# A change to a kernel

A Trainium2 kernel in raw Bass. Each change is traced through the code before it is run; then its result is given, and at the end why.

## The inputs

The reference program's inputs, by name, type and shape:

~~~text
L0_attn_x: float32 [4, 2048, 512]
L0_attn_input_weights: float32 [512, 512]
L0_attn_xis: float32 [512]
L0_attn_proj_matrix: float32 [512, 512]
L0_ffn_router_w: float32 [512, 64]
L0_ffn_gate_w: float32 [64, 512, 256]
L0_ffn_up_w: float32 [64, 512, 256]
L0_ffn_down_w: float32 [64, 256, 512]
L0_ffn_shared_gate_w: float32 [512, 256]
L0_ffn_shared_up_w: float32 [512, 256]
L0_ffn_shared_down_w: float32 [256, 512]
~~~

## The kernel

This version passes the check below. Parts that the changes do not touch are left out, as marked.

~~~python
from contextlib import ExitStack
import concourse.bass as bass
from concourse import mybir
ALU = mybir.AluOpType
ACT = mybir.ActivationFunctionType
F32 = mybir.dt.float32
F32R = mybir.dt.float32r
BF16 = mybir.dt.bfloat16
I32 = mybir.dt.int32
U32 = mybir.dt.uint32
AX_X = mybir.AxisListType.X
P = 128
H = 512
HB = H // P
TOKENS = 8192
GROUP = 512
J = GROUP // P
GROUPS = TOKENS // GROUP
E = 64
# ... lines 20 to 23 left out
CAP = 256
CB = CAP // P
I = 256
# ... lines 27 to 33 left out
GU = 2 * HB * I
DN = IB * H
OUTSIDE = 2 * SLOTS
SCATTER = 16 * J * K
class Turn:
# ... lines 39 to 42 left out
    def next(self):
        return Turn(self.i, 1, self.odd) if self.b == 0 else Turn(self.i + 1, 0, 1 - self.odd)
    def prev(self):
        return Turn(self.i, 0, self.odd) if self.b == 1 else Turn(self.i - 1, 1, 1 - self.odd)
def turn(n):
    return Turn(n // 2, n % 2, n // 2 % 2)
def four(i, k):
    return Turn(i + k // 2, k % 2, 1 - k // 2)
def at_least(eng, sem, value):
    if not (isinstance(value, int) and value <= 0):
        eng.wait_ge(sem, value)
def build(nc, x, iw, xis, proj, router_w, gate_w, up_w, down_w, sgate_w, sup_w, sdown_w, out):
    with ExitStack() as ctx:
# ... lines 56 to 65 left out
        before = sb("before", [P, P], BF16)
# ... lines 67 to 72 left out
        proj_hi = sb("proj_hi", [P, HB, H], F32R)
        proj_lo = sb("proj_lo", [P, HB, H], F32R)
        wt_hi = sb("wt_hi", [P, HB, H], F32R)
        wt_lo = sb("wt_lo", [P, HB, H], F32R)
        sgu_hi = sb("sgu_hi", [P, GU], F32R)
# ... lines 78 to 82 left out
        ab = sb("ab", [P, HB])
        ab2 = sb("ab2", [P, HB])
# ... lines 85 to 88 left out
        xbuf = [sb(f"xbuf{b}", [P, J, H]) for b in range(2)]
        xn = sb("xn", [P, J, H])
        xt_hi = [sb(f"xt_hi{b}", [P, HB, GROUP], F32R) for b in range(2)]
        xt_lo = [sb(f"xt_lo{b}", [P, HB, GROUP], F32R) for b in range(2)]
# ... lines 93 to 104 left out
        norm3 = sb("norm3", [P, J, 3])
        norm_row = [sb(f"norm_row{b}", [3, GROUP], F32R) for b in range(2)]
        feat = sb("feat", [P, 2, GROUP])
        feat_hi = sb("feat_hi", [P, HB, GROUP], F32R)
        feat_lo = sb("feat_lo", [P, HB, GROUP], F32R)
# ... lines 110 to 126 left out
        chosen = sb("chosen", [P, J, E], BF16)
# ... lines 128 to 135 left out
        raw = [sb(f"raw{b}", [P, GU + DN]) for b in range(2)]
# ... lines 137 to 143 left out
        iw_raw = raw[1][:, 0:HB * H].rearrange("p (c d) -> p c d", c=HB)
# ... lines 145 to 153 left out
        ptr = ps("ptr", [P, 2, 512])
        pmm2 = ps("pmm", [P, 2, 512])
        pout2 = ps("pout", [P, 2, 512])
        pmm = [pmm2[:, b, :] for b in range(2)]
        pout = [pout2[:, b, :] for b in range(2)]
        plog = ps("plog", [P, 512])
        ppos = ps("ppos", [P, 512])
# ... lines 161 to 167 left out
        proj_loaded = sem("proj_loaded")
        iw_loaded = sem("iw_loaded")
# ... lines 170 to 172 left out
        proj_scaled = sem("proj_scaled")
# ... lines 174 to 177 left out
        ab2_made = sem("ab2_made")
        router_hi_made = sem("router_hi_made")
        router_made = sem("router_made")
        shared_hi_made = sem("shared_hi_made")
        shared_lo_made = sem("shared_lo_made")
        vec_step = sem("vec_step")
        x_loaded = [sem(f"x_loaded{b}") for b in range(2)]
        moments_made = sem("moments_made")
        xn_made = sem("xn_made")
        norm3_made = sem("norm3_made")
        xn_stored = sem("xn_stored")
        w_made = sem("w_made")
        w_stored = sem("w_stored")
        turned = sem("turned")
        xt_hi_made = sem("xt_hi_made")
        xt_lo_made = sem("xt_lo_made")
        norm_row_made = sem("norm_row_made")
        dot_done = sem("dot_done")
        exp_done = sem("exp_done")
# ... lines 197 to 211 left out
        expn_made = sem("expn_made")
        chosen_made = sem("chosen_made")
        pos_done = sem("pos_done")
        slots_made = sem("slots_made")
# ... lines 216 to 219 left out
        gu_loaded = [sem(f"gu_loaded{b}") for b in range(2)]
# ... lines 221 to 246 left out
        def _(sp):
            def load_x(g):
                sp.dma_start(xbuf[g.b][:], x_groups[g.n]).then_inc(x_loaded[g.b], 16)
            def load_gate_up(b, gate, up):
                sp.dma_start(raw[b][:, 0:GU // 2].rearrange("p (c i) -> p c i", c=HB),
                             gate.rearrange("(c p) i -> p c i", p=P)).then_inc(gu_loaded[b], 16)
                sp.dma_start(raw[b][:, GU // 2:GU].rearrange("p (c i) -> p c i", c=HB),
                             up.rearrange("(c p) i -> p c i", p=P)).then_inc(gu_loaded[b], 16)
# ... lines 255 to 257 left out
            def store_xn(g):
                sp.wait_ge(xn_made, g.n + 1)
                sp.dma_start(rows_groups[g.n][:, :, 0:H], xn[:]).then_inc(xn_stored, 16)
            def store_w(g):
                sp.wait_ge(w_made, g.n + 1)
                sp.dma_start(rows_groups[g.n][:, :, H:ROW], weight[:]).then_inc(w_stored, 16)
            def load_residual(g):
                for a in range(2):
                    at_least(sp, out_stored[a], 16 * g.n)
                    sp.dma_start(outs[a][:], x_halves[g.n, a]).then_inc(residual_loaded[a], 16)
            def store_out(g, a):
                sp.wait_ge(out_free, 2 + J * g.n + 2 * a + 2)
                sp.dma_start(out_halves[g.n, a], outs[a][:]).then_inc(out_stored[a], 16)
            def group(g, load=True, last=False):
                load_residual(g)
                if load:
                    load_x(Turn(g.i + 1, g.b))
                if not last:
                    store_xn(g.next())
                store_out(g, 0)
                if not last:
                    store_w(g.next())
# ... lines 280 to 287 stand in the diff
            sp.wait_ge(consts_made, 1)
            sp.dma_start(slot_token.rearrange("(e s) o -> e (s o)", s=CAP), no_token).then_inc(table_made, 16)
            for c in range(SPARE // P):
                at = slice(TOKENS + c * P, TOKENS + (c + 1) * P)
                sp.dma_start(rows[at, :], zeros).then_inc(table_made, 16)
# ... lines 293 to 307 stand in the diff
                for b in range(2):
                    group(Turn(i, b))
            group(turn(GROUPS - 2), load=False)
            load_residual(turn(GROUPS - 1))
            for b in range(2):
                sp.wait_ge(scattered[b], SCATTER * GROUPS // 2)
            sp.dma_start(slot_rows, slot_token.rearrange("(q p) o -> q (p o)", p=P)).then_inc(
                slot_rows_loaded, 16)
            for a in range(2):
                store_out(turn(GROUPS - 1), a)
            def refill(e):
                b = e.b
                sp.wait_ge(egu_hi_made, e.n - 1)
                sp.wait_ge(egu_lo_made, e.n - 1)
                load_gate_up(b, gate_w[e.n], up_w[e.n])
                sp.wait_ge(edn_hi_made, e.n - 1)
                sp.wait_ge(edn_lo_made, e.n - 1)
# ... lines 325 to 329 left out
        def _(act):
            copy = ACT.Copy
            def features(s, r, hi, scale=None):
                act.wait_ge(dot_done, HB * s + r + 1)
                at_least(act, feat_lo_made, HB * s + r - 1)
                act.activation(feat[:, r % 2], pmm[r % 2], ACT.Exp).then_inc(exp_done, 1)
                act.wait_ge(exp_done, HB * s + r + 1)
                if scale is None:
                    act.activation(hi[:, r, :], feat[:, r % 2], copy).then_inc(feat_hi_made, 1)
                else:
                    act.activation(hi[:, r, :], feat[:, r % 2], copy, scale=scale).then_inc(feat_hi_made, 1)
            def hidden(g, i):
                act.wait_ge(gate_done, IB * g.n + i + 1)
                at_least(act, hid_made, IB * g.n + i)
                act.activation(gate_t[:], pmm[0], ACT.Tanh, scale=0.5).then_inc(tanh_done, 1)
            def hidden_hi(g, i):
                act.wait_ge(hid_made, IB * g.n + i + 1)
                act.activation(shid_hi[:, i, :], hid[:], copy).then_inc(hid_hi_made, 1)
            def copy_logits(g):
                act.wait_ge(logits_t_done, g.n + 1)
                at_least(act, chosen_made, g.n)
                act.activation(logits_t, plog[:], copy).then_inc(logits_t_made, 1)
            def exp_logits(g):
                act.wait_ge(logits_done, g.n + 1)
                act.activation(expn[:].rearrange("p j e -> p (j e)"), plog[:, 0:J * E], ACT.Exp,
                               scale=-1.0).then_inc(expn_made, 1)
            def hi_half(n, half, dst, psum=ptr):
                act.wait_ge(turned, 2 * n + half + 1)
                act.activation(dst[:, 2 * half:2 * half + 2, :], psum[:], copy).then_inc(xt_hi_made, 1)
            def hi_norm(g):
                act.activation(norm_row[g.b][:], ppos[0:3, :], copy).then_inc(norm_row_made, 1)
            def group(g, last=False):
                nxt = g.next()
                for r in range(HB):
                    features(1 + g.n, r, feat_hi)
                if not last:
                    hi_half(nxt.n + 2, 0, xt_hi[nxt.b])
                hidden(g, 0)
                if not last:
                    hi_half(nxt.n + 2, 1, xt_hi[nxt.b])
                    hi_norm(nxt)
                hidden_hi(g, 0)
                if not last:
                    copy_logits(nxt)
                if not last:
                    exp_logits(nxt)
                hidden(g, 1)
                hidden_hi(g, 1)
# ... lines 378 to 413 stand in the diff
            group(turn(1))
            with act.Fori(1, GROUPS // 2 - 1) as i:
                for b in range(2):
                    group(Turn(i, b))
            group(turn(GROUPS - 2))
            group(turn(GROUPS - 1), last=True)
            def gate_up_hi(e):
                act.wait_ge(gu_loaded[e.b], 32 * (e.i + (2 if e.b == 0 else 1)))
                act.activation(egu_hi[e.b], raw[e.b][:, 0:GU], copy).then_inc(egu_hi_made, 1)
            def down_hi(e):
                act.wait_ge(dn_loaded[e.b], 16 * (e.i + (2 if e.b == 0 else 1)))
                act.activation(edn_hi[e.b], raw[e.b][:, GU:], copy).then_inc(edn_hi_made, 1)
            def e_turned_hi(e):
                act.wait_ge(e_turned, e.n + 1)
                act.activation(xt_hi[e.b][:, :, 0:CAP], ptr_e, copy).then_inc(e_xt_hi_made, 1)
# ... lines 429 to 432 left out
            def e_hidden_hi(e):
                act.wait_ge(e_hid_made, e.n + 1)
                act.activation(hid_hi[:, e.b].rearrange("p a b -> p (a b)"), hid[:], copy).then_inc(
                    e_hid_hi_made, 1)
            def e_out(e):
                act.wait_ge(slot_w_made, e.n + 1)
                at_least(act, added, 16 * CB * (e.n - 1))
                for c in range(CB):
                    act.wait_ge(down_done, CB * e.n + c + 1)
                    act.activation(outs[e.b][:, c], pout[c], copy, scale=slot_w[e.q][:, c:c + 1]).then_inc(
# ... lines 443 to 469 left out
        def _(dve):
            steps = [0]
            def step(ins, base=0, apart=False):
                ins.then_inc(vec_step, 1)
                steps[0] += 1
                dve.wait_ge(vec_step, base + steps[0])
                if apart:
                    dve.memset(wait_carrier[:], 0.0)
            def split_norm(norm, base=0):
                step(dve.tensor_copy(norm_r[:], norm[:]), base)
                dve.tensor_copy(norm3[:, :, 0:2], norm_r[:].bitcast(F32).unsqueeze(2).to_broadcast([P, J, 2]))
                dve.tensor_tensor(norm3[:, :, 2], norm[:], norm_r[:].bitcast(F32), ALU.subtract).then_inc(
                    norm3_made, 1)
            def lo_half(n, half, hi, lo, psum=ptr):
                dve.wait_ge(xt_hi_made, 2 * n + half + 1)
                at = slice(2 * half, 2 * half + 2)
                dve.tensor_tensor(lo[:, at, :], psum[:], hi[:, at, :].bitcast(F32), ALU.subtract).then_inc(
                    xt_lo_made, 1)
            def features_lo(s, r, hi, lo, scale=1.0):
                dve.wait_ge(feat_hi_made, HB * s + r + 1)
                if isinstance(scale, float):
                    ins = dve.tensor_tensor(lo[:, r, :], feat[:, r % 2], hi[:, r, :].bitcast(F32), ALU.subtract)
                else:
                    ins = dve.scalar_tensor_tensor(out=lo[:, r, :], in0=feat[:, r % 2], scalar=scale,
                                                   in1=hi[:, r, :].bitcast(F32), op0=ALU.mult,
                                                   op1=ALU.subtract)
                ins.then_inc(feat_lo_made, 1)
            def moments(g):
                dve.wait_ge(x_loaded[g.b], 16 * (g.i + 1))
                for j in range(J):
                    ins = dve.bn_stats(stats[:, j, :], xbuf[g.b][:, j, :])
                ins.then_inc(moments_made, 1)
            def deviations(g, base):
                dve.wait_ge(moments_made, g.n + 1)
                dve.memset(wait_carrier[:], 0.0)
                for j in range(J):
                    ins = dve.bn_aggr(mean_var[:, j, :], stats[:, j, :])
                step(ins, base)
                step(dve.tensor_scalar(var_eps[:], mean_var[:, :, 1], EPS, None, ALU.add), base)
                step(dve.tensor_scalar(rstd2[:].bitcast(I32), var_eps[:].bitcast(I32), 1, None,
                                       ALU.arith_shift_right), base)
                step(dve.tensor_scalar(rstd[:].bitcast(I32), rstd2[:].bitcast(I32), -1.0,
                                       float(RSQRT_SEED), ALU.mult, ALU.add), base)
                for _ in range(3):
                    step(dve.tensor_tensor(rstd2[:], rstd[:], rstd[:], ALU.mult), base)
                    step(dve.scalar_tensor_tensor(out=rstd2[:], in0=rstd2[:], scalar=-0.5, in1=var_eps[:],
                                                  op0=ALU.mult, op1=ALU.mult), base)
# ... lines 517 to 525 stand in the diff
                ins.then_inc(xn_made, 1)
                step(dve.tensor_tensor(rstd2[:], rstd[:], rstd[:], ALU.mult), base)
                step(dve.scalar_tensor_tensor(out=norm[:], in0=mean_var[:, :, 1], scalar=float(H),
                                              in1=rstd2[:], op0=ALU.mult, op1=ALU.mult), base)
                split_norm(norm, base)
            def scores(g, base):
                dve.wait_ge(expn_made, g.n + 1)
                step(dve.tensor_scalar(expn[:], expn[:], 1.0, None, ALU.add), base)
                step(dve.reciprocal(score[:], expn[:]), base)
            def best_in_group(base):
                step(dve.tensor_reduce(gmax[:], score[:].rearrange("p j (g e) -> p (j g) e", e=EG), AX_X,
                                       ALU.max), base)
            def rank_groups(base):
                other = gmax[:].unsqueeze(2).to_broadcast([P, J, RG, RG])
                own = gmax[:].unsqueeze(3).to_broadcast([P, J, RG, RG])
                dve.tensor_tensor(beats[:, :, :, 0:RG], other, own, ALU.is_gt)
                step(dve.tensor_tensor(beats[:, :, :, RG:], other, own, ALU.is_equal), base)
                step(dve.tensor_tensor(beats[:, :, :, RG:], beats[:, :, :, RG:],
                                       lower[:].unsqueeze(1).to_broadcast([P, J, RG, RG]), ALU.mult), base)
                step(dve.tensor_reduce(rank[:], beats[:].rearrange("p j g o -> p (j g) o"), AX_X, ALU.add), base)
            def choose(g, base):
                step(dve.scalar_tensor_tensor(
                    out=masked[:].rearrange("p j (g e) -> p (j g) e", e=EG),
                    in0=rank[:].unsqueeze(2).to_broadcast([P, J * RG, EG]), scalar=float(TOP_GROUPS),
                    in1=score[:].rearrange("p j (g e) -> p (j g) e", e=EG), op0=ALU.is_lt, op1=ALU.mult), base,
                    apart=True)
                for j in range(J):
                    ins = dve.max(top[:, j, :], masked[:, j, :])
                step(ins, base, apart=True)
                for j in range(J):
# ... lines 556 to 562 stand in the diff
                at_least(dve, w_stored, 16 * g.n)
                step(dve.scalar_tensor_tensor(out=weight[:], in0=taken[:], scalar=0.0, in1=masked[:],
                                              op0=ALU.is_lt, op1=ALU.mult), base)
# ... lines 566 to 574 stand in the diff
                                         op0=ALU.is_lt, op1=ALU.mult)
                step(dve.tensor_tensor(key[:], expert_base[:].unsqueeze(1).to_broadcast([P, J, E]), pos,
                                       ALU.subtract), base)
                step(dve.tensor_tensor(key[:], key[:], masked[:], ALU.mult), base, apart=True)
                for j in range(J):
                    ins = dve.max(key8[:, j, :], key[:, j, :])
                step(ins, base)
                at_least(dve, scattered[g.b], SCATTER * g.i)
                dve.tensor_scalar(slots[g.b][:], key8[:], -1.0, float(OUTSIDE), ALU.mult, ALU.add).then_inc(
                    slots_made, 1)
            def hidden(g, i, base):
                dve.wait_ge(tanh_done, IB * g.n + i + 1)
                step(dve.scalar_tensor_tensor(out=gate_a[:], in0=gate_t[:], scalar=1.0, in1=pmm[0],
                                              op0=ALU.add, op1=ALU.mult), base)
                dve.wait_ge(up_done, IB * g.n + i + 1)
                at_least(dve, hid_hi_made, IB * g.n + i)
                dve.scalar_tensor_tensor(out=hid[:], in0=gate_a[:], scalar=0.5, in1=pmm[1],
                                         op0=ALU.mult, op1=ALU.mult).then_inc(hid_made, 1)
            def hidden_lo(g, i):
                dve.wait_ge(hid_hi_made, IB * g.n + i + 1)
                dve.tensor_tensor(shid_lo[:, i, :], hid[:], shid_hi[:, i, :].bitcast(F32),
                                  ALU.subtract).then_inc(hid_lo_made, 1)
# ... lines 597 to 601 left out
            def group(g, base, before_last=False, last=False):
                nxt = g.next()
                features_lo(1 + g.n, 0, feat_hi, feat_lo)
                if not last:
                    deviations(nxt, base)
                features_lo(1 + g.n, 1, feat_hi, feat_lo)
                if not last:
                    normalise(nxt, base)
                features_lo(1 + g.n, 2, feat_hi, feat_lo)
                features_lo(1 + g.n, 3, feat_hi, feat_lo)
                if not last:
                    lo_half(nxt.n + 2, 0, xt_hi[nxt.b], xt_lo[nxt.b])
# ... lines 614 to 619 stand in the diff
                    rank_groups(base)
                hidden(g, 1, base)
                if not last:
                    choose(nxt, base)
                hidden_lo(g, 1)
                if not last:
                    weigh(nxt, base)
                output(g, 0)
                if not last:
                    place(nxt, base)
                output(g, 1)
                if last:
                    gate_up_lo(turn(0))
                    dve.wait_ge(slot_rows_turned, 1)
                    dve.tensor_copy(slot_cols[:], plog[:, 0:P]).then_inc(slot_cols_made, 1)
# ... lines 635 to 640 left out
            def gate_up_lo(e):
                dve.wait_ge(egu_hi_made, e.n + 1)
                dve.tensor_tensor(egu_lo[e.b], raw[e.b][:, 0:GU], egu_hi[e.b].bitcast(F32),
                                  ALU.subtract).then_inc(egu_lo_made, 1)
            dve.memset(earlier[0][:], 0.0).then_inc(out_free, 2)
            dve.wait_ge(xis_turned, 1)
            dve.tensor_copy(ab[:], ppos[:, 0:HB]).then_inc(ab_made, 1)
            dve.wait_ge(ab_made, 1)
            step(dve.scalar_tensor_tensor(out=corr[:], in0=ab[:], scalar=-0.5, in1=ab[:], op0=ALU.mult,
                                          op1=ALU.mult))
            step(dve.tensor_copy(corr_r[:], corr[:]))
            dve.tensor_copy(corr3[:, :, 0], corr_r[:].bitcast(F32))
# ... lines 653 to 690 stand in the diff
                    group(Turn(i, b), start + per_group * (2 * i + b))
                    assert steps[0] == per_group, steps
            steps[0] = 0
            group(turn(GROUPS - 2), start + per_group * (GROUPS - 2), before_last=True)
            steps[0] = 0
            group(turn(GROUPS - 1), start + per_group * (GROUPS - 1), last=True)
            def down_lo(e):
                dve.wait_ge(edn_hi_made, e.n + 1)
                dve.tensor_tensor(edn_lo[e.b], raw[e.b][:, GU:], edn_hi[e.b].bitcast(F32),
                                  ALU.subtract).then_inc(edn_lo_made, 1)
            def e_turned_lo(e):
                dve.wait_ge(e_xt_hi_made, e.n + 1)
                dve.tensor_tensor(xt_lo[e.b][:, :, 0:CAP], ptr_e, xt_hi[e.b][:, :, 0:CAP].bitcast(F32),
# ... lines 704 to 708 left out
            def e_hidden(e):
# ... lines 710 to 713 left out
                dve.tensor_tensor(hid[:], gate_t[:], pmm[1], ALU.mult).then_inc(e_hid_made, 1)
# ... lines 715 to 738 left out
        def _(pe):
            def products(psum, pairs, first=True, final=True):
                for n, (lh, ll, rh, rl) in enumerate(pairs):
                    pe.matmul(psum, lh, rh, start=first and n == 0, stop=False)
                    pe.matmul(psum, lh, rl, start=False, stop=False)
                    ins = pe.matmul(psum, ll, rh, start=False, stop=final and n == len(pairs) - 1)
                return ins
            def turn_half(n, src, half, small=None, psum=ptr, free=None):
                at_least(pe, xt_lo_made, 2 * n + half if free is None else free)
                for h in range(2):
                    for j in range(J):
                        at = (2 * half + h) * P
                        ins = pe.transpose(psum[:, h, j * P:(j + 1) * P], src[:, j, at:at + P], ident[:])
                if small is not None:
                    for j in range(J):
                        ins = pe.transpose(ppos[0:3, j * P:(j + 1) * P], small[:, j, :], ident[:])
                ins.then_inc(turned, 1)
            def dots(s, r, hi, lo, row):
                at = slice(r * P, (r + 1) * P)
                products(pmm[r % 2], [(proj_hi[:, d, at], proj_lo[:, d, at], hi[:, d, :], lo[:, d, :])
                                         for d in range(HB)], final=False)
                pe.matmul(pmm[r % 2], corr_row[:, at], row[:], start=False, stop=True).then_inc(dot_done, 1)
            def dense_dots(g):
                pe.wait_ge(xt_lo_made, 2 * (g.n + 2) + 2)
                pe.wait_ge(norm_row_made, g.n + 2)
                for r in range(HB):
                    if r < 2:
                        at_least(pe, hid_made, IB * g.n)
                    pe.wait_ge(exp_done, HB * (g.n + 1) + r - 1)
                    dots(1 + g.n, r, xt_hi[g.b], xt_lo[g.b], norm_row[g.b])
            def shared_products(g, i, m, blocks=range(HB)):
                if 0 not in blocks:
                    pass
                elif i == 0:
                    pe.wait_ge(exp_done, HB * (g.n + 2) - 1 + m)
                else:
                    pe.wait_ge(hid_made, IB * g.n + 1)
                final = HB - 1 in blocks
                at = [slice(m * HB * I + h * I + i * P, m * HB * I + h * I + (i + 1) * P) for h in range(HB)]
                ins = products(pmm[m], [(sgu_hi[:, at[h]], sgu_lo[:, at[h]], xt_hi[g.b][:, h, :],
                                         xt_lo[g.b][:, h, :]) for h in blocks],
                               first=0 in blocks, final=final)
# ... lines 781 to 788 stand in the diff
                        ins = pe.matmul(plog[:], router[:, h, :], part[g.b][:, h, :],
                                        start=(h == 0 and part is xt_hi),
                                        stop=(h == HB - 1 and part is xt_lo))
                ins.then_inc(logits_t_done, 1)
            def fold_logits(g):
                pe.wait_ge(logits_t_made, g.n + 1)
                for j in range(J):
# ... lines 796 to 806 stand in the diff
                pe.matmul(pos, ones[:], earlier[g.b][:].unsqueeze(1).to_broadcast([P, J, E]), start=False,
                          stop=True).then_inc(pos_done, 1)
            def attention(g, j):
                at = slice(j * P, (j + 1) * P)
                pe.wait_ge(feat_lo_made, HB * (g.n + 2))
                pe.wait_ge(out_free, J * g.n + j + 1)
                products(pout[j % 2], [(feat_hi[:, r, at], feat_lo[:, r, at], wt_hi[:, r, :], wt_lo[:, r, :])
                                          for r in range(HB)], final=False)
            def shared_down(g, j):
                at = slice(j * P, (j + 1) * P)
                pe.wait_ge(hid_lo_made, IB * (g.n + 1))
                products(pout[j % 2], [(shid_hi[:, i, at], shid_lo[:, i, at], sdn_hi[:, i * H:(i + 1) * H],
                                           sdn_lo[:, i * H:(i + 1) * H]) for i in range(IB)],
                         first=False).then_inc(out_done, 1)
            def output(g, j):
                attention(g, j)
                shared_down(g, j)
            def group(g):
                nxt = g.next()
                first = isinstance(g.n, int) and g.n == 0
                dense_dots(g)
                pe.wait_ge(xn_made, nxt.n + 1)
                pe.wait_ge(norm3_made, nxt.n + 2)
                turn_half(nxt.n + 2, xn, 0)
# ... lines 831 to 839 stand in the diff
                shared_products(g, 1, 0, (2, 3))
                shared_products(g, 1, 1)
                attention(g, 0)
                attention(g, 1)
                positions(nxt)
                if first:
                    pe.wait_ge(shared_lo_made, 2)
                shared_down(g, 0)
                shared_down(g, 1)
                output(g, 2)
                output(g, 3)
            def last_group(g):
# ... lines 852 to 858 left out
                shared_down(g, 0)
                shared_down(g, 1)
                output(g, 2)
                pe.wait_ge(slot_rows_loaded, 16)
                pe.wait_ge(expn_made, GROUPS)
                pe.transpose(plog[:, 0:P], slot_rows, ident[:]).then_inc(slot_rows_turned, 1)
                output(g, 3)
# ... lines 866 to 898 stand in the diff
                for b in range(2):
                    group(Turn(i, b))
            group(turn(GROUPS - 2))
            last_group(turn(GROUPS - 1))
            def e_turn(e):
                pe.wait_ge(gathered[e.b], 16 * CB * (e.i + 1))
                at_least(pe, e_xt_lo_made, e.n)
                for h in range(HB):
                    for c in range(CB):
                        ins = pe.transpose(ptr_e[:, h, c * P:(c + 1) * P], xe[e.b][:, c, h * P:(h + 1) * P],
                                           ident[:])
                ins.then_inc(e_turned, 1)
            def e_gate_up(e, parts=(0, 1)):
# ... lines 912 to 914 left out
                for m in parts:
                    for i in range(IB):
                        at = [slice(m * HB * I + h * I + i * P, m * HB * I + h * I + (i + 1) * P)
                              for h in range(HB)]
                        ins = products(pmm[m][:, i * CAP:(i + 1) * CAP], [
                            (egu_hi[e.b][:, at[h]], egu_lo[e.b][:, at[h]], xt_hi[e.b][:, h, 0:CAP],
                             xt_lo[e.b][:, h, 0:CAP]) for h in range(HB)])
                    ins.then_inc((e_gate_done, e_up_done)[m], 1)
# ... lines 923 to 952 left out
        def _(pool):
            steps = [0]
            def step(ins):
                ins.then_inc(pool_step, 1)
# ... lines 957 to 961 left out
            pool.wait_ge(pool_step, steps[0])
# ... lines 963 to 972 left out
            pool.wait_ge(pool_step, steps[0])
# ... lines 974 to 981 left out
            pool.wait_ge(pool_step, steps[0])
            pool.tensor_copy(expert_base[:], expert_base_i[:]).then_inc(consts_made, 1)
            pool.wait_ge(shared_hi_made, 1)
            pool.tensor_tensor(sgu_lo[:], raw[0][:, 0:GU], sgu_hi[:].bitcast(F32), ALU.subtract).then_inc(
                shared_lo_made, 1)
            pool.wait_ge(shared_hi_made, 2)
            pool.tensor_tensor(sdn_lo[:], raw[0][:, GU:], sdn_hi[:].bitcast(F32), ALU.subtract).then_inc(
# ... lines 989 to 992 left out
            with pool.Fori(0, GROUPS // 2) as i:
                for b in range(2):
                    g = Turn(i, b)
                    pool.wait_ge(slots_made, g.n + 1)
# ... lines 997 to 1024 left out
            pool.wait_ge(xn_stored, 16 * GROUPS)
# ... lines 1026 to 1033 left out
            def stage(e):
                wait_apart(slot_w_made, e.n + 2, pool_sink2)
                nxt = e.next()
# ... lines 1037 to 1063 left out
~~~

## The check

Each version is built for the chip and then run in the instruction-level simulator with its race detector on. The run must end, and the outputs must be finite and agree with the reference within bounds. A version can fail by a data race, a semaphore race, a deadlock, NaN or inf, wrong values, a read of memory that it has not written, or a refusal by the build. The simulator fills memory that was never written with NaN and refuses most reads of bytes that still belong to an earlier tile.

## Change 1, to the kernel above

~~~diff
--- before.py
+++ after.py
@@ -280,8 +280,8 @@
                 store_out(g, 1)
             sp.dma_start(xis_row[:], xis.rearrange("(c p) -> c p", p=P)).then_inc(xis_loaded, 16)
             sp.dma_start(xbuf[1][:], proj.rearrange("(c p) d -> p c d", p=P)).then_inc(proj_loaded, 16)
+            sp.dma_start(iw_raw, iw.rearrange("(c p) d -> p c d", p=P)).then_inc(iw_loaded, 16)
             load_x(turn(0))
-            sp.dma_start(iw_raw, iw.rearrange("(c p) d -> p c d", p=P)).then_inc(iw_loaded, 16)
             sp.dma_start(router_raw, router_w.rearrange("(c p) e -> p c e", p=P)).then_inc(router_loaded, 16)
             load_gate_up(0, sgate_w, sup_w)
             load_down(0, sdown_w)
@@ -293,15 +293,15 @@
                 sp.dma_start(out[at, :], zeros[:, 0:H]).then_inc(table_made, 16)
             sp.wait_ge(turned, 2)
             load_x(turn(1))
-            store_xn(turn(0))
-            sp.wait_ge(turned, 6)
+            sp.wait_ge(turned, 4)
             load_gate_up(1, gate_w[1], up_w[1])
             load_down(1, down_w[1])
-            store_w(turn(0))
+            store_xn(turn(0))
             sp.wait_ge(shared_lo_made, 2)
             load_gate_up(0, gate_w[0], up_w[0])
             load_down(0, down_w[0])
             sp.wait_ge(table_made, 16 * (1 + 2 * SPARE // P))
+            store_w(turn(0))
             group(turn(0))
             group(turn(1))
             with sp.Fori(1, GROUPS // 2 - 1) as i:
@@ -378,36 +378,41 @@
             act.wait_ge(ab_made, 1)
             act.activation(ab2[:], ab[:], ACT.Exp, scale=2.0).then_inc(ab2_exp, 1)
             act.wait_ge(proj_loaded, 16)
-            for r in range(HB):
+            for r in range(HB // 2):
                 ins = act.activation(xbuf[1][:, r, :], xbuf[1][:, r, :], copy, scale=ab[:, r:r + 1])
             ins.then_inc(proj_scaled, 1)
-            act.wait_ge(iw_loaded, 16)
-            for r in range(HB):
+            def square_sum(r):
                 ins = act.activation(square[:] if r % 2 == 0 else gate_t[:], iw_raw[:, r, :], ACT.Square,
                                      accum_out=iw_norm[:, r:r + 1])
                 if r >= 1:
                     ins.then_inc(iw_norm_made, 1)
                     act.wait_ge(iw_norm_made, r)
-            for half in range(2):
-                hi_half(0, half, proj_hi, (ptr, pmm2)[half])
+            hi_half(0, 0, proj_hi, ptr)
+            act.wait_ge(iw_loaded, 16)
+            square_sum(0)
+            square_sum(1)
+            hi_half(0, 1, proj_hi, pmm2)
+            square_sum(2)
+            square_sum(3)
             act.wait_ge(corr_turned, 1)
             act.activation(corr_row[:], ppos[0:3, :], copy).then_inc(corr_row_made, 1)
+            for half in range(2):
+                hi_half(1, half, xt_hi[1], (pout2, ptr)[half])
+            hi_norm(turn(1))
             act.wait_ge(router_loaded, 16)
             act.activation(router[:, :, 0:E], router_raw, copy).then_inc(router_hi_made, 1)
+            act.wait_ge(ab2_made, 1)
+            features(0, 0, wt_hi, scale=ab2[:, 0:1])
+            act.wait_ge(gu_loaded[0], 32)
+            act.activation(sgu_hi[:], raw[0][:, 0:GU], copy).then_inc(shared_hi_made, 1)
+            features(0, 1, wt_hi, scale=ab2[:, 1:2])
+            features(0, 2, wt_hi, scale=ab2[:, 2:3])
             for half in range(2):
-                hi_half(1, half, xt_hi[0], (pout2, ptr)[half])
+                hi_half(2, half, xt_hi[0], (pout2, ptr)[half])
             hi_norm(turn(0))
-            for half in range(2):
-                hi_half(2, half, xt_hi[1], (pout2, ptr)[half])
-            hi_norm(turn(1))
+            features(0, 3, wt_hi, scale=ab2[:, 3:4])
             copy_logits(turn(0))
             exp_logits(turn(0))
-            act.wait_ge(ab2_made, 1)
-            for r in range(HB):
-                features(0, r, wt_hi, scale=ab2[:, r:r + 1])
-                if r == 1:
-                    act.wait_ge(gu_loaded[0], 32)
-                    act.activation(sgu_hi[:], raw[0][:, 0:GU], copy).then_inc(shared_hi_made, 1)
             act.wait_ge(dn_loaded[0], 16)
             act.activation(sdn_hi[:], raw[0][:, GU:], copy).then_inc(shared_hi_made, 1)
             group(turn(0))
@@ -517,9 +522,8 @@
                     step(dve.scalar_tensor_tensor(out=rstd[:], in0=rstd2[:], scalar=1.5, in1=rstd[:],
                                                   op0=ALU.add, op1=ALU.mult), base)
             def normalise(g, base):
-                if not isinstance(g.n, int) or g.n > 0:
-                    dve.wait_ge(turned, 2 * (g.n + 2))
-                    dve.wait_ge(xn_stored, 16 * g.n)
+                dve.wait_ge(turned, 2 * (g.n + 2))
+                at_least(dve, xn_stored, 16 * g.n)
                 for j in range(J):
                     ins = dve.tensor_scalar(xn[:, j, :], xbuf[g.b][:, j, :], mean_var[:, j, 0:1],
                                             rstd[:, j:j + 1], ALU.subtract, ALU.mult)
@@ -556,7 +560,7 @@
                     ins = dve.match_replace(taken[:, j, :], top[:, j, :], masked[:, j, :], -1.0)
                 step(ins, base)
                 dve.tensor_scalar(chosen[:], taken[:], 0.0, None, ALU.is_lt).then_inc(chosen_made, 1)
-            def weigh(g, base):
+            def weigh(g, base, counted=False):
                 step(dve.tensor_reduce(wsum[:], top[:], AX_X, ALU.add), base)
                 step(dve.tensor_scalar(wsum[:], wsum[:], 1e-9, None, ALU.max), base)
                 step(dve.reciprocal(wsum[:], wsum[:]), base)
@@ -566,9 +570,12 @@
                 dve.scalar_tensor_tensor(out=weight[:], in0=weight[:], scalar=SCALE,
                                          in1=wsum[:].unsqueeze(2).to_broadcast([P, J, E]),
                                          op0=ALU.mult, op1=ALU.mult).then_inc(w_made, 1)
+                if not counted:
+                    count(base)
+            def count(base):
                 step(dve.tensor_reduce(nchosen[:], chosen[:].rearrange("p j e -> p e j"), AX_X, ALU.add), base)
-            def place(g, base):
-                pos = ppos[:, 0:J * E].rearrange("p (j e) -> p j e", j=J)
+            def place(g, base, psum=ppos[:, 0:J * E]):
+                pos = psum.rearrange("p (j e) -> p j e", j=J)
                 dve.wait_ge(pos_done, g.n + 1)
                 dve.tensor_tensor(earlier[1 - g.b][:], earlier[g.b][:], nchosen[:], ALU.add)
                 dve.scalar_tensor_tensor(out=masked[:], in0=pos, scalar=float(CAP), in1=chosen[:],
@@ -614,6 +621,9 @@
                     lo_half(nxt.n + 2, 1, xt_hi[nxt.b], xt_lo[nxt.b])
                 hidden(g, 0, base)
                 hidden_lo(g, 0)
+                outputs(g, base, before_last, last)
+            def outputs(g, base, before_last=False, last=False):
+                nxt = g.next()
                 if not last:
                     scores(nxt, base)
                     best_in_group(base)
@@ -653,38 +663,59 @@
             dve.tensor_copy(corr3[:, :, 2], corr_r[:].bitcast(F32))
             dve.tensor_tensor(corr3[:, :, 1], corr[:], corr_r[:].bitcast(F32), ALU.subtract).then_inc(
                 corr3_made, 1)
-            moments(turn(0))
-            deviations(turn(0), 0)
-            normalise(turn(0), 0)
+            dve.wait_ge(proj_loaded, 16)
+            for r in range(HB // 2, HB):
+                ins = dve.tensor_scalar(xbuf[1][:, r, :], xbuf[1][:, r, :], ab[:, r:r + 1], None, ALU.mult)
+            ins.then_inc(proj_scaled, 1)
             dve.wait_ge(ab2_exp, 1)
             dve.tensor_scalar(ab2[:], ab2[:], 1.0 / H, None, ALU.mult).then_inc(ab2_made, 1)
             for half in range(2):
                 lo_half(0, half, proj_hi, proj_lo, (ptr, pmm2)[half])
-            for half in range(2):
-                lo_half(1, half, xt_hi[0], xt_lo[0], (pout2, ptr)[half])
             dve.wait_ge(iw_norm_made, HB - 1)
             split_norm(iw_norm)
+            for half in range(2):
+                lo_half(1, half, xt_hi[1], xt_lo[1], (pout2, ptr)[half])
+            moments(turn(0))
+            dve.wait_ge(ab2_made, 1)
+            features_lo(0, 0, wt_hi, wt_lo, scale=ab2[:, 0:1])
+            deviations(turn(0), 0)
+            features_lo(0, 1, wt_hi, wt_lo, scale=ab2[:, 1:2])
+            normalise(turn(0), 0)
             dve.wait_ge(router_hi_made, 1)
             dve.tensor_tensor(router[:, :, E:], router_raw, router[:, :, 0:E].bitcast(F32),
                               ALU.subtract).then_inc(router_made, 1)
+            moments(turn(1))
+            features_lo(0, 2, wt_hi, wt_lo, scale=ab2[:, 2:3])
             for half in range(2):
-                lo_half(2, half, xt_hi[1], xt_lo[1], (pout2, ptr)[half])
+                lo_half(2, half, xt_hi[0], xt_lo[0], (pout2, ptr)[half])
+            features_lo(0, 3, wt_hi, wt_lo, scale=ab2[:, 3:4])
+            deviations(turn(1), 0)
             dve.wait_ge(consts_made, 1)
             scores(turn(0), 0)
-            best_in_group(0)
-            rank_groups(0)
-            features_lo(0, 0, wt_hi, wt_lo, scale=ab2[:, 0:1])
-            features_lo(0, 1, wt_hi, wt_lo, scale=ab2[:, 1:2])
-            choose(turn(0), 0)
-            weigh(turn(0), 0)
-            features_lo(0, 2, wt_hi, wt_lo, scale=ab2[:, 2:3])
-            place(turn(0), 0)
-            features_lo(0, 3, wt_hi, wt_lo, scale=ab2[:, 3:4])
-            moments(turn(1))
+            def first_group(g, base):
+                nxt = g.next()
+                features_lo(1, 0, feat_hi, feat_lo)
+                best_in_group(base)
+                rank_groups(base)
+                features_lo(1, 1, feat_hi, feat_lo)
+                normalise(nxt, base)
+                features_lo(1, 2, feat_hi, feat_lo)
+                choose(g, base)
+                features_lo(1, 3, feat_hi, feat_lo)
+                lo_half(nxt.n + 2, 0, xt_hi[nxt.b], xt_lo[nxt.b])
+                count(base)
+                place(g, base, plog[:, J * E:])
+                lo_half(nxt.n + 2, 1, xt_hi[nxt.b], xt_lo[nxt.b])
+                hidden(g, 0, base)
+                hidden_lo(g, 0)
+                weigh(g, base, counted=True)
+                outputs(g, base)
             start, per_group = steps[0], 35
-            for n in range(2):
-                steps[0] = 0
-                group(turn(n), start + per_group * n)
+            steps[0] = 0
+            first_group(turn(0), start)
+            start += steps[0] - per_group
+            steps[0] = 0
+            group(turn(1), start + per_group)
             with dve.Fori(1, GROUPS // 2 - 1) as i:
                 for b in range(2):
                     steps[0] = 0
@@ -781,8 +812,7 @@
                 if final:
                     ins.then_inc((gate_done, up_done)[m], 1)
             def logits(g):
-                first = isinstance(g.n, int) and g.n == 0
-                pe.wait_ge(xt_lo_made, 4 if first else 2 * (g.n + 2) + 2)
+                pe.wait_ge(xt_lo_made, 2 * (g.n + 2) + 2)
                 at_least(pe, expn_made, g.n)
                 for h in range(HB):
                     for part in (xt_hi, xt_lo):
@@ -796,11 +826,11 @@
                     ins = pe.matmul(plog[:, j * E:(j + 1) * E], logits_t[:, j * P:(j + 1) * P], fold[:],
                                     start=True, stop=True)
                 ins.then_inc(logits_done, 1)
-            def positions(g):
+            def positions(g, psum=ppos[:, 0:J * E]):
                 pe.wait_ge(chosen_made, g.n + 1)
                 pe.wait_ge(norm_row_made, g.n + 2)
                 at_least(pe, slots_made, g.n)
-                pos = ppos[:, 0:J * E].rearrange("p (j e) -> p j e", j=J)
+                pos = psum.rearrange("p (j e) -> p j e", j=J)
                 pe.matmul(pos, before[:], chosen[:], start=True, stop=False)
                 for k in range(1, J):
                     pe.matmul(pos[:, k:, :], ones[:], chosen[:, 0:J - k, :], start=False, stop=False)
@@ -831,9 +861,17 @@
                 if first:
                     pe.wait_ge(shared_lo_made, 1)
                 shared_products(g, 0, 0)
-                at_least(pe, slots_made, nxt.n)
+                if first:
+                    pe.wait_ge(norm_row_made, 2)
+                else:
+                    pe.wait_ge(slots_made, nxt.n)
                 turn_half(nxt.n + 2, xn, 1, norm3)
+                if first:
+                    pe.wait_ge(expn_made, 1)
+                    positions(g, plog[:, J * E:])
                 shared_products(g, 0, 1)
+                if first:
+                    pe.wait_ge(slots_made, 1)
                 logits(nxt)
                 shared_products(g, 1, 0, (0, 1))
                 fold_logits(nxt)
@@ -866,33 +904,33 @@
             pe.wait_ge(ident_made, 1)
             pe.wait_ge(xis_loaded, 16)
             pe.transpose(ppos[:, 0:HB], xis_row[:], ident[0:HB, 0:HB]).then_inc(xis_turned, 1)
-            pe.wait_ge(proj_scaled, 1)
+            pe.wait_ge(proj_scaled, 2)
             turn_half(0, xbuf[1], 0, free=0)
             turn_half(0, xbuf[1], 1, psum=pmm2, free=0)
             pe.wait_ge(corr3_made, 1)
             for r in range(HB):
                 ins = pe.transpose(ppos[0:3, r * P:(r + 1) * P], corr3[:, r, :], ident[:])
             ins.then_inc(corr_turned, 1)
-            pe.wait_ge(xn_made, 1)
-            turn_half(1, xn, 0, psum=pout2, free=0)
+            pe.wait_ge(iw_loaded, 16)
+            turn_half(1, iw_raw, 0, psum=pout2, free=0)
             pe.wait_ge(norm3_made, 1)
             pe.wait_ge(corr_row_made, 1)
-            turn_half(1, xn, 1, norm3, free=1)
-            turn_half(2, iw_raw, 0, psum=pout2, free=3)
-            pe.wait_ge(norm3_made, 2)
+            turn_half(1, iw_raw, 1, norm3, free=1)
+            pe.wait_ge(xt_lo_made, 4)
             pe.wait_ge(norm_row_made, 1)
-            turn_half(2, iw_raw, 1, norm3, free=4)
+            for r in range(HB):
+                if r >= 2:
+                    pe.wait_ge(exp_done, r - 1)
+                if r == HB - 1:
+                    pe.wait_ge(xn_made, 1)
+                    turn_half(2, xn, 0, psum=pout2, free=3)
+                    pe.wait_ge(norm3_made, 2)
+                    turn_half(2, xn, 1, norm3, free=4)
+                dots(0, r, xt_hi[1], xt_lo[1], norm_row[1])
             pe.wait_ge(router_made, 1)
             logits(turn(0))
             pe.wait_ge(consts_made, 1)
             fold_logits(turn(0))
-            pe.wait_ge(xt_lo_made, 6)
-            pe.wait_ge(norm_row_made, 2)
-            for r in range(HB):
-                if r >= 2:
-                    pe.wait_ge(exp_done, r - 1)
-                dots(0, r, xt_hi[1], xt_lo[1], norm_row[1])
-            positions(turn(0))
             group(turn(0))
             group(turn(1))
             with pe.Fori(1, GROUPS // 2 - 1) as i:
~~~

### Trace

1. Hunks in order.
 - SP: iw load moved before load_x(turn(0)); after `turned` 2, load_x(turn(1)); the wait for 6 becomes 4 before raw[1] is refilled; store_xn(0) and store_w(0) move later.
 - ACT: rows 0-1 of proj are scaled there; iw is turned as n=1 into xt_hi[1], x group 0 as n=2 into xt_hi[0]; features(0,·) are interleaved; hi_norm(turn(1)) comes first.
 - DVE: normalise waits `turned` 2*(g.n+2); count() is split from weigh(); place takes a psum; outputs() is split from group; the prologue scales rows 2-3; first_group is new.
 - PE: logits wait; positions psum; group(0) runs positions(0) in plog; the prologue is reordered.

2. Scaling of proj in xbuf[1]. ACT scales r=0,1 and DVE r=2,3; each last instruction increments proj_scaled, and PE waits 2. Both wait proj_loaded 16. DVE's read of ab follows `dve.wait_ge(ab_made, 1)`; ACT's wait is the same. Only the last of each pair increments, and each engine's queue is strict FIFO, as the old four-row loop relied on. tensor_scalar takes a [P,1] pointer scalar and SBUF operands, so it is legal. Rows are disjoint.

3. xbuf[1] refill: SP waits turned ≥ 2, reached after both halves of n=0 have been transposed from xbuf[1]. Increments on `turned` come only from PE in order, so 2 means both halves. Closed.

4. raw[1] refill at `turned` ≥ 4. iw_raw's readers are PE's n=1 turns (turned 3 and 4) and ACT's square_sum on iw_raw. Is ACT finished at turned 4? The second n=1 turn comes after `pe.wait_ge(norm3_made, 1)`; norm3_made 1 comes from split_norm(iw_norm), after DVE waits iw_norm_made ≥ HB-1 = 3. square_sum(1), (2), (3) increment, so 3 includes the last; square_sum(0) precedes on ACT and `act.wait_ge(iw_norm_made, r)` spaces them. DVE reads no iw_raw. router_raw's place is unprinted; the old code refilled raw[1] after turned 6, whose norm3 2 preceded only iw. If router_raw lies in raw[1], its readers (ACT router_hi, DVE router_made) were not implied formerly either: turned 6 required xt_lo_made 4, norm3 2 and nothing of router_lo. In old DVE order split_norm preceded router_made, so router_raw was not protected by turned 6 and must lie elsewhere.

5. square_sum outputs: even r to square, odd to gate_t. hi_half(0,1) between them touches proj_hi only. If `square` aliases something is unprinted. gate_t's next writer is ACT hidden.

6. PSUM in the prologue. n=0: ptr, pmm2. n=1 half 0: pout2, free=0, first use. n=1 half 1: ptr, free=1, so xt_lo_made ≥ 1, meaning lo_half(0,0) has read ptr; ACT's read came before. The ppos[0:3] norm turn waits corr_row_made 1, so the corr read is done. n=2 half 0: pout2, free=3 means lo_half(1,0) is done. n=2 half 1: ptr, free=4; PE has already waited xt_lo_made ≥ 4. ppos for n=2 waits norm_row_made 1 earlier, so hi_norm(turn(1)) has read. pmm for dots(0,0): lo_half(0,1) is done at xt_lo_made ≥ 2.

7. Prologue deadlock test. PE r=0: xt_lo_made 4, norm_row 1. ACT: after hi_norm(turn(1)), router, ab2_made, features(0,0) needs dot_done 1. DVE: moments(0), ab2_made, features_lo 0, deviations, which runs split_norm? The printed lines place split_norm in normalise. features_lo(0,1) needs feat_hi 2: ACT features(0,1). normalise(0) waits turned 4: met. ACT features(0,2): dot_done 3, feat_lo_made ≥ 1. PE r=2 waits exp_done 1, r=3 waits exp_done 2, then xn_made 1, after DVE features_lo 1: fine. Then turn n=2 half 0 (turned 5), norm3 2, turned 6. DVE after normalise: router, moments(1) (x_loaded[1] ≥ 16), features_lo(0,2) needs feat_hi 3, and dot 3 came before the turn. DVE lo_half(2,0) needs xt_hi 5; ACT after features(0,2) does hi_half(2,·), no wait on DVE. ACT features(0,3): dot_done 4, issued by PE after the turns; feat_lo ≥ 2. No cycle.

8. x_loaded[1] is only 16 at this point. deviations(turn(1)) reads stats from moments(1), and overwrites mean_var and rstd. normalise(0) ended with step reads waited and split_norm; norm_r is rewritten only in the next split_norm. But xn of group 0 used rstd; later steps wait on the FIFO. xbuf[1] group 1 is read by normalise(nxt) inside first_group; does SP overwrite xbuf[1]? group(0) does load_x(Turn(1,0)), into xbuf[0], then store_xn(1) which waits xn_made 2, then group(1) loads xbuf[1] afterwards. xn_made 2 covers it.

9. xbuf[0] overwrite by group(0): SP has waited store_xn(0) (xn_made 1) and store_w(0). Closed.

10. normalise(1) in first_group: turned ≥ 2*3 = 6 means the n=2 turns have read xn; xn_stored ≥ 16 means store_xn(0) is done. SP issues store_xn(0) before waiting shared_lo_made 2, after turned 4 and raw[1] loads. Good. normalise(0): at_least(xn_stored, 0) is skipped.

11. SP store_w(0) now sits before group(0), after shared_lo_made 2 and table waits. w_made 1 comes from weigh(0) in first_group. Before SP's group(0) loads residuals and xbuf[0], it waits w_made 1. Weigh(0) follows DVE hidden(0,0) and lo_half(3,1), needing PE shared_products(0,·) and xbuf[1]; shared_lo_made 2 does not depend on anything SP issues after its wait for it. Does the refill of raw[0] depend on sdn_hi? shared_lo_made 2 covers pool's reads, which wait ACT's. No cycle.

12. PE group(0): dense_dots(0) waits xt_lo_made 2*2+2 = 6, norm_row_made 2: hi_norm(0) gives 2; r=0 waits exp_done 3, r=1 4, r=2 5, r=3 6. dots(1,r) reads xt[0], norm_row[0]: x group 0, right. proj dots for s=0 used xt[1] and norm_row[1] for iw, right. ACT hi_half(3) into xt_hi[1] comes after turn 3, which follows dots(0,·).

13. xn_made 2 for turn 3 half 0: DVE first_group does features_lo(1,0), features_lo(1,1), then normalise(1). features_lo(1,·) needs PE dots(1,0..1). PE is through all four dots before waiting xn_made; dot r=3 needs exp_done 6, i.e. features(1,1); features(1,2) waits feat_lo ≥ 5, features_lo(1,0). best_in_group precedes normalise(1); it needs scores(0), needing expn from ACT before group. No cycle. turn 3 half 0 into ptr: xt_lo_made ≥ 6.

14. positions(0) in plog[:, 256:512]: `J * E` = 256, width 256. Last reader of that bank before positions(0): exp_logits(0) reads plog[:,0:256]; PE waits expn_made 1. chosen_made 1: choose(0) follows features_lo(1,2); its increment precedes features_lo(1,3). positions waits norm_row_made 2: reached. ACT hi_half(3,0) precedes hidden(0,0); turned 7 is issued. start=True on plog clears the bank's bits, but logits(0) is folded and read; fine. Then `pe.wait_ge(slots_made, 1)` before logits(1) writes plog: place(0) has read pos. slots_made needs DVE lo_half(3,0): xt_hi_made 7, turned 7; count, place: pos_done 1. All come before lo_half(3,1). PE's shared_products(0,1) needs exp_done HB*2-1+1 = 8, met without DVE hidden. But ACT's hidden(0,0) precedes hi_half(3,1): it needs gate_done 1, issued. Closed.

15. The norm turn of group 1 into ppos[0:3] in group(0): the old wait was slots_made ≥ 1, now norm_row_made 2, since ppos holds no positions. norm3_made 3 is waited earlier (`nxt.n + 2` = 3). Does DVE write norm3 for 3 while PE n=2 still reads? normalise(1) waits turned 6. And ppos positions(1) in group(1) waits norm_row 3: hi_norm(1). Closed.

16. place(0) clobbers `masked` and key before weigh(0) runs. Weigh contains `in1=masked[:]`: weight = (taken < 0) * masked. In first_group, the order is choose, count, place, then `weigh(g, base, counted=True)`. place writes `masked[:]` with (pos < CAP) * chosen, an is_lt/mult whose out is in line 575's preceding text.

17. Is `out=masked` really what is written? The printed diff context shows `dve.scalar_tensor_tensor(out=masked[:], in0=pos, scalar=float(CAP), in1=chosen[:],`. choose writes masked = gated score, max and match_replace read it, and weigh multiplies (taken<0) by it. After place(0), masked is a 0/1 flag, so weight for group 0 becomes flag × SCALE / sum of top scores rather than score × SCALE / sum. No line restores masked between place(0) and weigh(0): lo_half, hidden, hidden_lo do not touch it. wsum reads top, intact. With sigmoid scores `1/(1+exp(-x))` below 1, group 0's routing weights are inflated for all 512 tokens, and kept ones equal each other. Over-capacity picks get 0, harmless early.

18. Do the weights reach the output? store_w sends weight to rows[.., H:ROW], which feeds slot_w, the scale in e_out. So 512 of 8192 tokens carry wrong expert weights, by a factor of about 1/score (near 2 for scores near 0.5). The exact tolerance is unprinted.

19. Remaining places. Step counts: weigh without counted has the same steps, so group(1) stays 35. start is corrected by steps[0]-35, and group(1) has base start+35, matching total. place's `earlier[1]` add uses nchosen: count(0) steps before. group(1) choose overwrites chosen after pos_done 1, waited by place. SP's other waits hold. No hazard or cycle appears ahead of the value fault.

20. Ranking: step 17 is certain on every schedule: weights finite but wrong for group 0. All instructions stay ordered on DVE, so it is no race: masked's write and read sit on one engine with steps between. The expected failure is wrong values, with the remaining doubt being whether the check's bounds notice one group in sixteen.

Verdict before the run: it gives wrong values (chance of passing: 6 in 100).

### Result

The version failed with a data race.

~~~text
RaceCondition: Single-core race (core 0)
READ(chosen) without proper synchronization with prior op WRITE(chosen) which is DVE instruction #106, but this READ is only synchronized with DVE instructions through #105.
Prior Instruction I-1031 : DVE TensorScalarPtr wait:S[vec_step]>=44 out=[dt.bfloat16@chosen_set:[[256, 128], [1, 256]]] in=[dt.float32@taken_set:[[256, 128], [1, 256]], 0] op0=AluOpType.is_lt reverse0=False op1=AluOpType.bypass reverse1=False apply_transpose=False is_tensor_scalar_addr=False is_scalar_tensor_tensor=False is_tensor_tensor_scan=False negate_second_output=False  update:S[chosen_made]++1
Current Instruction I-1036 : DVE TensorReduce out=[dt.float32@nchosen_set:[[64, 128], [1, 64]]] in=[dt.bfloat16@chosen_set:[[256, 128], [1, 64], [64, 4]]] op=AluOpType.add axis=AxisListType.X  update:S[vec_step]++1
~~~

## Trying a fix

I-1036, the `nchosen` reduction in `count`, reads `chosen` while covered only through DVE instruction #105; #106 is I-1031, which writes `chosen` at the end of `choose`. The printed wait for 44 belongs to I-1031. That write increments `chosen_made`, not `vec_step`. Formerly `weigh`'s own steps waited on later `vec_step` counts before the reduction. `first_group` calls `count(base)` first, after `features_lo` and `lo_half`, whose waits count ACT's increments made before that write. Its line `weigh(g, base, counted=True)` carries a second fault, found by steps 16 and 17: `place` overwrites `masked` first. A wait on `chosen_made` would cure only the race. Running the uncounted `weigh` in place of `count`, ahead of `place`, supplies both orders and needs no other buffer.

~~~diff
--- before.py
+++ after.py
@@ -704,10 +704,9 @@
                 features_lo(1, 3, feat_hi, feat_lo)
                 lo_half(nxt.n + 2, 0, xt_hi[nxt.b], xt_lo[nxt.b])
-                count(base)
+                weigh(g, base)
                 place(g, base, plog[:, J * E:])
                 lo_half(nxt.n + 2, 1, xt_hi[nxt.b], xt_lo[nxt.b])
                 hidden(g, 0, base)
                 hidden_lo(g, 0)
-                weigh(g, base, counted=True)
                 outputs(g, base)
             start, per_group = steps[0], 35
~~~

The steps of `weigh` again wait past the write of `chosen` before the reduction, and `masked` still holds scores when the weights are formed. For group 0 the `w_stored` wait is skipped, so no new wait can close a cycle. The number of steps in `first_group` is unchanged, and `start` follows it anyway. The remaining risk is a later race, hidden until now, in the reordered handover to group 1 or in a left-out alias. Chance of passing: 80 in 100.

The patched version passed the check.

The run confirms that the patched version meets the check (not run on a chip). It cures the fault for the check: the restored steps cover the write. It gives up the late `weigh` and the separate `count`; a wait before `count`, with `weigh` before `place`, would keep the latter. "ACT's increments made before that write" is false: nothing orders them against it.

## Why change 1 failed

The rule is in the message and the Trainium skill's VectorE page: on VectorE a read after a write needs synchronization that covers the write, such as a semaphore wait. Before the change a wait on a later instruction of DVE's in-order queue gave that cover. PE's `chosen_made` wait does not help, since `pos_done` is waited for only in `place`, after `count`. That page also measured that one intervening DVE op removed stale reads; two stand here.

On a chip. Only the checker objects to this; by the code and the pages no harm to the result on a chip follows (not run).

The trace in hindsight. Step 19 went wrong in "No hazard or cycle appears ahead of the value fault": its "nchosen: count(0) steps before" checked the sum's result, not its input `chosen`. Step 20's "All instructions stay ordered on DVE, so it is no race" holds for `masked`, which has `step` waits between its write and its read, but issue order alone is not completion, and the `chosen` write has no such wait. Step 8's "later steps wait on the FIFO" leans on the same idea, but its conclusion holds: the waited `step` that follows the `xn` writes in `normalise` covers their reads of `rstd`.

Step 17's overwrite of `masked`, a fault apart from the race, is as printed: `place` writes it before `weigh` reads it. The failing run stopped at the race and the patched version removes that order, so neither shows whether the check's bounds would have caught it. Step 20 ranked it first without knowing those bounds, while the earlier race went unseen.

Three smaller slips changed nothing. In step 4, ACT's router read was implied by the old wait for `turned` 6, since `xt_lo_made` 4 needs `hi_half(1, 1)`, which ACT ran after it; only DVE's read was not implied. In step 11, `at_least(dve, w_stored, 16 * g.n)` stands in `weigh`, not in `choose`. In step 15, positions(1) runs in PE's group(0), as `positions(nxt)`.

To carry over. When a read is moved ahead of a block of waited steps on the same VectorE queue, list each buffer it reads whose last write was not itself waited for, and check that some remaining wait covers that write's completion.
